# A change to a kernel

A Trainium2 kernel in raw Bass. Each change is traced through the code before it is run; then its result is given, and at the end why.

## The inputs

From the reference program:

~~~python
kernel_name = 'mk_seq_postln_d1_jaxref_r8_f57cc1'
~~~

The reference program's inputs, by name, type and shape:

~~~text
L0_attn_hidden_states: float32 [2, 512, 512]
L0_attn_up_w: float32 [128, 512]
L0_attn_gate_w: float32 [128, 512]
L0_attn_local_point: float32 [128]
L0_attn_local_approx_output: float32 [512, 128]
L0_attn_fuse_weight: float32 [512, 128, 6]
L0_attn_discount_factor: float32 [6]
L0_attn_ffn_gate_w: float32 [1248, 512]
L0_attn_ffn_up_w: float32 [1248, 512]
L0_attn_ffn_down_w: float32 [512, 1248]
L0_ffn_w1: float32 [1376, 512]
L0_ffn_w2: float32 [1376, 512]
L0_ffn_w3: float32 [512, 1376]
~~~

## The kernel

This version passes the check below. Parts that the changes do not touch are left out, as marked.

~~~python
from contextlib import ExitStack
import numpy as np
import concourse.bass as bass
from concourse import mybir
F32 = mybir.dt.float32
F32R = mybir.dt.float32r
I8 = mybir.dt.int8
ALU = mybir.AluOpType
ACT = mybir.ActivationFunctionType
AX_X = mybir.AxisListType.X
P = 128
TOK = 1024
D = 512
DC = D // P
HALF = 512
TT = TOK // P
S = 128
G = 6
F1 = 1248
F2 = 1376
C1 = -(-F1 // P)
C2 = -(-F2 // P)
KEEP_FROM = 5
THD = 2.5
EPS = 1e-5
NR = 4
NL = 2
BLOCK = 64
TINY = 1.1754943508222875e-38
CODE = np.array([-1.0, -0.6961928009986877, -0.5250730514526367, -0.39491748809814453, -0.28444138169288635,
                 -0.18477343022823334, -0.09105003625154495, 0.0, 0.07958029955625534, 0.16093020141124725,
                 0.24611230194568634, 0.33791524171829224, 0.44070982933044434, 0.5626170039176941,
                 0.7229568362236023, 1.0], dtype=np.float32)
BOUND = (CODE[:-1] + CODE[1:]) * np.float32(0.5)
ZERO_CODE = 7
LINES = [(8.0, -2.614500284194946, None, 11),
         (11.721246, 0.033609863, 6, 7), (3.8734622, 0.03419585, 5, 8), (2.2824347, 0.03547603, 4, 9),
         (1.583047, 0.037728466, 3, 10), (1.03987, -0.021664752, 2, 12), (0.79781735, -0.0128265545, 1, 13),
         (0.5849408, -0.0039138836, 0, 14)]
LINES = [(float(np.float32(s)), float(np.float32(b)), low, high) for s, b, low, high in LINES]
NB = len(LINES)
def on_line(x, s, b):
    return float(np.float32(float(x) * s + b))
for s_, b_, low_, high_ in LINES:
    assert on_line(BOUND[high_], s_, b_) <= 0.5 < on_line(np.nextafter(BOUND[high_], np.float32(2)), s_, b_)
    if low_ is not None:
        assert on_line(BOUND[low_], s_, b_) < -0.5 <= on_line(np.nextafter(BOUND[low_], np.float32(2)), s_, b_)
def code_rises():
    up, down = {}, {}
    for rises, order in ((up, CODE), (down, -CODE[::-1])):
        for k in range(len(order) - 1):
            r = np.float32(order[k + 1] - order[k])
            near = (r, np.nextafter(r, np.float32(2)), np.nextafter(r, np.float32(0)))
            rises[k] = float([x for x in near if np.float32(order[k] + x) == order[k + 1]][0])
    return up, {NB * 2 - 2 - k: r for k, r in down.items()}
UP, DOWN = code_rises()
LIMITS = [(0.0 if low is None else -DOWN[low], UP[high]) for _, _, low, high in LINES]
def summed(element):
    total = np.float32(0)
    for (_, _, low, high), (least, most) in zip(LINES, LIMITS):
        above, below = element > BOUND[high], low is not None and element <= BOUND[low]
        total = np.float32(total + np.float32(most if above else least if below else 0))
    return total
for k_, code_ in enumerate(CODE):
    assert summed(BOUND[k_] if k_ < len(BOUND) else np.float32(1)) == code_
UW = 1024
PAIR = 2 * F2
PAIR_BLOCKS = PAIR // BLOCK
ROW_BLOCKS = PAIR_BLOCKS // 2
W3_PARTS = 3
NARROW = ROW_BLOCKS // W3_PARTS
UNITS = C2 + 2 * W3_PARTS
def unit_rows(u):
    return min(P, F2 - u * P) if u < C2 else P
def unit_width(u):
    return UW if u < C2 or (u - C2) % W3_PARTS == 2 else 2 * NARROW * BLOCK
def w3_unit_of(q, c):
    return C2 + W3_PARTS * q + min(2, (2 * c + 2) // NARROW)
STEPS = [(u, k) for _, u, k in sorted((NB * u + 1.8 * k, u, k)
                                      for u in range(UNITS) for k in range(NB))]
FIRST = {u: STEPS.index((u, 0)) for u in range(UNITS)}
LAST = {u: STEPS.index((u, NB - 1)) for u in range(UNITS)}
LEAD = 4
PREP = {u: max(0, FIRST[u] - LEAD) for u in range(UNITS)}
PREPS = {s: [u for u in range(UNITS) if PREP[u] == s] for s in range(len(STEPS))}
START_STEPS, TERM_STEPS, PAIR_STEPS, DOWN_STEPS, TILE_STEPS, FFN_STEPS, LAST_STEPS = 1, 1.6, 2.1, 1.9, 1.3, 2.2, 1.1
TILE_UNTIL = 6
AHEAD = 2
H_SLOTS = 6
H_AHEAD = 4
EARLY = 2
TAIL = 3
NORM_GROUPS = [range(0, 4), range(4, 8)]
def deal():
    done, plan, most = 0, {}, PREP[C2]
    def give(key, upto):
        nonlocal done
        upto = min(most, max(done, int(upto)))
        plan[key] = (done, upto)
        done = upto
    give("start", START_STEPS)
    for m in range(G + 1):
        give(("term", m), START_STEPS + TERM_STEPS * m)
    base = done
    for i in range(2 * C1):
        give(("pair", 1, i), base + PAIR_STEPS * (i + 1))
    base = done
    for f in range(C1 - TAIL):
        give(("down", 1, f), base + DOWN_STEPS * (f + 1))
    base = done
    for t in range(TT):
        give(("tile", t), max(base + TILE_STEPS * min(t + 1, TILE_UNTIL), LAST[0] + 1 if t == 0 else 0))
    base, most = done, len(STEPS)
    for i in range(2 * C2):
        need = LAST[min(i // 2 + 1, C2 - 1)] + 1 if i % 2 == 0 else 0
        if i == 2 * C2 - 2:
            need = LAST[w3_unit_of(0, AHEAD - 1)] + 1
        give(("pair", 2, i), max(base + FFN_STEPS * (i + 1), need))
    base = done
    for n in range(2 * C2):
        ahead = min(n + AHEAD, 2 * C2 - 1)
        give(("down", 2, n), max(base + LAST_STEPS * (n + 1), LAST[w3_unit_of(ahead // C2, ahead % C2)] + 1))
    assert done == len(STEPS)
    return plan
PLAN = deal()
JOBS = ([("pre", 0)] + [("fuse", m) for m in range(G + 1)] + [("in", f) for f in range(C1)]
        + [("out", f) for f in range(C1)] + [("nf4in", f) for f in range(C2)]
        + [("nf4out", n) for n in range(2 * C2)])
JOB = {job: j for j, job in enumerate(JOBS)}
RAW_JOBS = 1 + (G + 1) + 2 * C1
RAW_SLOTS = 5
H_JOBS = [("out", f) for f in range(C1)] + [("nf4out", n) for n in range(2 * C2)]
VECTOR_LO = [("out", f) for f in range(H_AHEAD, C1, 2)]
GPSIMD_LO = [job for job in H_JOBS if job not in VECTOR_LO]
STAGE2 = {job: n for n, job in enumerate([("fuse", m) for m in range(G + 1)] + [("out", f) for f in range(C1)]
                                         + [("nf4out", n) for n in range(2 * C2)])}
SUMS = [(G + 1, 1), (C1, TAIL), (C2, 1), (C2, TAIL)]
ENDS = [stop for n0, (count, tail) in zip([0, G + 1, G + 1 + C1, G + 1 + C1 + C2], SUMS)
        for stop in [(n0 + count - tail, n0 + count)]]
def rows(f, width):
    return min(P, width - f * P)
def job_rows(job):
    kind, f = job
    return P if kind == "fuse" else rows(f, F1) if kind == "out" else rows(f % C2, F2)
def build(nc, xT, xN, w_pre, w_fuse, w_in, w_out, point, discount, w1, w2, w3, ident_in, out):
    with ExitStack() as ctx:
        def sb(name, shape, dt=F32):
            return ctx.enter_context(nc.sbuf_tensor(name, shape, dt))
        def sem(name):
            return ctx.enter_context(nc.semaphore(name))
        x_hi, x_lo = sb("x_hi", [P, DC, TOK], F32R), sb("x_lo", [P, DC, TOK], F32R)
        R = sb("R", [P, TT, D])
        h = sb("h", [P, C2 * TOK])
        w_hi, w_lo = sb("w_hi", [P, 2, 1024], F32R), sb("w_lo", [P, 2, 1024], F32R)
        l_hi, l_lo = sb("l_hi", [P, 2, TOK], F32R), sb("l_lo", [P, 2, TOK], F32R)
        raw = sb("raw", [P, 2 * PAIR])
        Q = sb("Q", [P, C2, UW])
        acc = sb("acc", [P, 2, UW])
        side = sb("side", [P, NR, UW], I8)
        level0 = sb("level0", [P, UW])
        amax, rcp = sb("amax", [P, 4, UW // BLOCK]), sb("rcp", [P, 2, UW // BLOCK])
        ident = sb("ident", [P, P])
        point_sb, disc, fact = sb("point_sb", [P, 1]), sb("disc", [P, G]), sb("fact", [P, G])
        stats, mv = sb("stats", [P, TT, 2, 6]), sb("mv", [P, TT, 2])
        std = sb("std", [P, 5, TT])
        PS = ctx.enter_context(nc.psum_tensor("PS", [P, 8, 512], F32))
        xT_raw = h[:, 0:DC * TOK].rearrange("p (c t) -> p c t", c=DC)
        delta, ta, tb, kept = (h[:, (DC + i) * TOK:(DC + i + 1) * TOK] for i in range(4))
        spare = h[:, (C2 - 1) * TOK:C2 * TOK]
        def level(s):
            if s % NL == 0:
                return level0
            return spare if STEPS[s][0] < C2 else Q[:, 0, :]
        term_tile = [None, ta, tb, ta, tb, ta, tb]
        def w_raw(j):
            return raw[:, (j % RAW_SLOTS) * 1024:(j % RAW_SLOTS) * 1024 + 1024]
        def narrow(j):
            return {"fuse": 2, "out": 2, "nf4out": 4}.get(JOBS[j][0], 1)
        def w_slot(w, j, p, n):
            first = (j // 2) % narrow(j) * (1024 // narrow(j))
            return w[0:p, j % 2, first:first + n]
        h_slots = ([(l_hi[:, i, :], l_lo[:, i, :]) for i in range(2)]
                   + [(x[:, 2 * i, :], x[:, 2 * i + 1, :]) for x in (x_lo, x_hi) for i in range(2)])
        assert len(h_slots) == H_SLOTS
        def job_shape(j):
            kind, f = JOBS[j]
            if kind in ("pre",):
                return P, 2 * DC * P
            if kind == "fuse":
                return P, D
            if kind == "in":
                return P, 2 * DC * rows(f, F1)
            return rows(f, F1), D
# ... lines 194 to 207 left out
        s_lhi = sem("s_lhi")
        s_llo_t = sem("s_llo_t")
        s_llo_h = sem("s_llo_h")
        s_llo_v = sem("s_llo_v")
        s_pre = sem("s_pre")
        s_pre_read = sem("s_pre_read")
        s_t = sem("s_t")
        s_keep = sem("s_keep")
# ... lines 216 to 218 left out
        s_l_used = sem("s_l_used")
# ... lines 220 to 224 left out
        s_nrm = sem("s_nrm")
        s_side = sem("s_side")
        s_level = sem("s_level")
        s_step = sem("s_step")
        s_dq = sem("s_dq")
        s_tr = sem("s_tr")
        s_w3tr = sem("s_w3tr")
        block = ctx.enter_context(nc.Block())
        def wait_stage2(eng, n):
            for i, (first, stop) in enumerate(ENDS):
                if first <= n < stop:
                    eng.wait_ge(s_tile, TT * (i + 1))
                    return
            eng.wait_ge(s_l_used, n + 1 - sum(stop - first for first, stop in ENDS if stop <= n))
        def wait_w_slot(eng, j):
            kind, f = JOBS[j]
            before = j - 2 * narrow(j) if f >= 2 * narrow(j) or narrow(j) == 1 else JOB[kind, f % 2] - 2
            if before < 0:
                return
            kind, f = JOBS[before]
            if kind == "pre":
                eng.wait_ge(s_pre, 2)
            elif kind in ("in", "nf4in"):
                eng.wait_ge(s_pair, 2 * (f + 1) + (2 * C1 if kind == "nf4in" else 0))
            else:
                wait_stage2(eng, STAGE2[JOBS[before]])
        def wait_h_slot(eng, job):
            kind, c = job
            layer = 1 if kind == "out" else 2
            if c >= H_SLOTS:
                wait_stage2(eng, STAGE2[kind, c - H_SLOTS])
            elif c < EARLY:
                eng.wait_ge(s_tile, TT * layer)
            else:
                eng.wait_ge(s_pair, 2 * C1 + (2 * C2 if layer == 2 else 0))
        def pair_bank(layer, i):
            return 2 * ((i + layer - 1) % 3)
        def lo_of_h(eng, ops, job, done):
            p, c = job_rows(job), job[1] % C2
            hi, lo = h_slots[job[1] % H_SLOTS]
            eng.wait_ge(s_lhi, G + 1 + H_JOBS.index(job) + 1)
            wait_h_slot(eng, job)
            ops.tensor_tensor(lo[0:p, :], h[0:p, c * TOK:(c + 1) * TOK], hi[0:p, :].bitcast(F32),
                              ALU.subtract).then_inc(done, 1)
        def unit_count(u):
            return sum(2 if x >= C2 and (x - C2) % W3_PARTS == 2 else 1 for x in range(u + 1))
        def scaled(u):
            return 3 * unit_count(u)
        normalised = quantised = unit_count
        def w3_tile(q):
            return raw[:, q * PAIR:(q + 1) * PAIR]
        def unit_read(u):
            if u < C2:
                return Q[0:unit_rows(u), u, :]
            q, a = divmod(u - C2, W3_PARTS)
            row = ROW_BLOCKS * BLOCK
            if a < 2:
                return w3_tile(q)[:, 0:2 * row].rearrange("p (r n) -> p r n", r=2)[
                    :, :, a * NARROW * BLOCK:(a + 1) * NARROW * BLOCK]
            return w3_tile(q)[:, BLOCK:BLOCK + 2 * row].rearrange("p (r n) -> p r n", r=2)[
                :, :, (2 * NARROW - 1) * BLOCK:]
        def unit_parts(u):
            p = unit_rows(u)
            if u < C2:
                return [(Q[0:p, u, :].rearrange("p (b e) -> p b e", e=BLOCK), 0, UW // BLOCK)]
            q, a = divmod(u - C2, W3_PARTS)
            if a < 2:
                return [(unit_read(u).rearrange("p r (b e) -> p r b e", e=BLOCK), 0, 2 * NARROW)]
            first = w3_tile(q)[:, 2 * NARROW * BLOCK:3 * NARROW * BLOCK]
            second = w3_tile(q)[:, PAIR - (NARROW + 1) * BLOCK:PAIR]
            return [(first.rearrange("p (b e) -> p b e", e=BLOCK), 0, NARROW),
                    (second.rearrange("p (b e) -> p b e", e=BLOCK), NARROW + 1, NARROW + 1)]
        def per_block(t, u, b, n):
            v = t[0:unit_rows(u), u % t.shape[1], b:b + n]
            return v.rearrange("p (r b) -> p r b", r=2) if n == 2 * NARROW else v
        def spread(t, u, b, n):
            v, p = per_block(t, u, b, n), unit_rows(u)
            if n == 2 * NARROW:
                return v.unsqueeze(3).broadcast_to([p, 2, NARROW, BLOCK])
            return v.unsqueeze(2).broadcast_to([p, n, BLOCK])
        def out_bank(q, t):
            return ((4, 5, 0, 1), (2, 3, 4, 5))[q][t // 2]
        def adds(s):
            return sum(1 for x in range(s + 1) if STEPS[x][1] > 0)
        def add_place(u, k):
            return adds(STEPS.index((u, k)))
        @block.sync
        def _(sp):
            def load_job(j):
                kind, f = JOBS[j]
                if j >= RAW_SLOTS:
                    if j == RAW_SLOTS:
                        sp.wait_ge(s_wlo0, 1)
                    else:
                        sp.wait_ge(s_wlo, j - RAW_SLOTS)
                p, n = job_shape(j)
                src = {"pre": lambda: w_pre, "fuse": lambda: w_fuse[f], "in": lambda: w_in[:, f * 1024:f * 1024 + n],
                       "out": lambda: w_out[f * P:f * P + p, :]}[kind]()
                sp.dma_start(w_raw(j)[0:p, 0:n], src).then_inc(s_raw[j % RAW_SLOTS], 16)
            def load_unit(u):
                p = unit_rows(u)
                sp.dma_start(Q[0:p, u, 0:D], w1[u * P:u * P + p, :]).then_inc(s_q[u], 16)
                sp.dma_start(Q[0:p, u, D:2 * D], w2[u * P:u * P + p, :]).then_inc(s_q[u], 16)
            load_job(0)
            for c in range(DC):
                sp.dma_start(xT_raw[:, c, :], xT[:, c, :]).then_inc(s_x[c], 16)
            sp.dma_start(point_sb[:], point).then_inc(s_point, 16)
            sp.dma_start(disc[:], discount.broadcast_to([P, G])).then_inc(s_point, 16)
            load_unit(0)
            load_job(1)
            load_unit(1)
            for j in range(2, RAW_SLOTS):
                load_job(j)
            sp.dma_start(R[:], xN).then_inc(s_R, 16)
            sp.dma_start(ident[:], ident_in).then_inc(s_ident, 16)
            for u in range(2, C2):
                load_unit(u)
            for j in range(RAW_SLOTS, RAW_JOBS):
                load_job(j)
            sp.wait_ge(s_wlo, RAW_JOBS - 1)
            for q in range(2):
                sp.dma_start(w3_tile(q), w3[q * P:(q + 1) * P, :]).then_inc(s_w3[q], 16)
            for t in range(TT):
                sp.wait_ge(s_norm, TT + t + 1)
                sp.dma_start(out[t * P:(t + 1) * P, :], R[:, t, :]).then_inc(s_out, 16)
            sp.wait_ge(s_out, 16 * TT)
        @block.scalar
        def _(act):
            def copy(dst, src, **kw):
                return nc.scalar.activation(dst, src, ACT.Copy, **kw)
            def step_functions(key):
                a, b = PLAN[key]
                for s in range(a, b):
                    u, k = STEPS[s]
                    p, width = unit_rows(u), unit_width(u)
                    if k == 0:
                        act.wait_ge(s_nrm, normalised(u))
                        if u >= C2 and (u - C2) % W3_PARTS == 2:
                            act.wait_ge(s_dq, quantised(u - 2))
                    if s >= NR:
                        act.wait_ge(s_level, s - NR + 1)
                    dst = side[0:p, s % NR, 0:width]
                    if u >= C2:
                        dst = dst.rearrange("p (r n) -> p r n", r=2)
                    nc.scalar.activation(dst, unit_read(u), ACT.Copy, scale=LINES[k][0],
                                         bias=LINES[k][1]).then_inc(s_side, 1)
            def split_raw(j):
                p, n = job_shape(j)
                act.wait_ge(s_raw[j % RAW_SLOTS], 16 * (j // RAW_SLOTS + 1))
                wait_w_slot(act, j)
                copy(w_slot(w_hi, j, p, n), w_raw(j)[0:p, 0:n]).then_inc(s_whi, 1)
            def split_h(job):
                kind, c = job
                p = job_rows(job)
                act.wait_ge(s_h, 2 * (c % C2 + 1) + (2 * C1 if kind == "nf4out" else 0))
                wait_h_slot(act, job)
                c %= C2
                copy(h_slots[job[1] % H_SLOTS][0][0:p, :], h[0:p, c * TOK:(c + 1) * TOK]).then_inc(s_lhi, 1)
            def silu(i, layer):
                f, half, g = i // 2, i % 2, i + (layer - 1) * 2 * C1
                p, bank = rows(f, F1 if layer == 1 else F2), pair_bank(layer, i)
                act.wait_ge(s_pair, g + 1)
                if layer == 2 and i == 0:
                    act.wait_ge(s_llo_h, sum(1 for kind, _ in GPSIMD_LO if kind == "out"))
                nc.scalar.activation(h[0:p, f * TOK + half * HALF:f * TOK + (half + 1) * HALF], PS[0:p, bank, :],
                                     ACT.Silu).then_inc(s_silu, 1)
            def root_of_variance(layer, group):
                act.wait_ge(s_ln, layer * len(NORM_GROUPS) + NORM_GROUPS.index(group) + 1)
                a, b = group[0], group[-1] + 1
                nc.scalar.activation(std[:, 1, a:b], std[:, 0, a:b], ACT.Sqrt).then_inc(s_sqrt, 1)
# ... lines 395 to 415 left out
            for i in range(2 * C1):
# ... lines 417 to 419 left out
                silu(i, 1)
                if i % 2 == 1 and 1 <= i // 2 <= EARLY:
                    split_h(("out", i // 2 - 1))
            for f in range(C1):
# ... lines 424 to 429 left out
                if f < C1 - TAIL:
                    step_functions(("down", 1, f))
            for group in NORM_GROUPS:
                for t in group:
                    step_functions(("tile", t))
                root_of_variance(0, group)
            def split_nf4(f):
                j, m = JOB["nf4in", f], rows(f, F2)
                act.wait_ge(s_tr, f + 1)
                wait_w_slot(act, j)
                copy(w_slot(w_hi, j, P, 2 * DC * m).rearrange("p (c m) -> p c m", m=m),
                     PS[:, 6:8, :].rearrange("p b (c m) -> p (b c) m", m=P)[:, :, 0:m]).then_inc(s_whi, 1)
# ... lines 442 to 447 left out
            def split_w3(n):
                j, p = JOB["nf4out", n], rows(n % C2, F2)
                act.wait_ge(s_w3tr, n + 1)
                wait_w_slot(act, j)
                copy(w_slot(w_hi, j, p, 2 * P).rearrange("p (j r) -> p r j", r=2),
                     PS[0:p, 6 + n % 2, 0:2 * P].rearrange("p (r j) -> p r j", r=2)).then_inc(s_whi, 1)
            for i in range(2 * C2):
                step_functions(("pair", 2, i))
                if i == 2 * C2 - 1:
                    split_w3(0)
                silu(i, 2)
                if i % 2 == 0 and i // 2 + 1 < C2:
                    split_nf4(i // 2 + 1)
                if i % 2 == 1 and 1 <= i // 2 <= EARLY:
                    split_h(("nf4out", i // 2 - 1))
            for n in range(1, AHEAD):
                split_w3(n)
            for n in range(2 * C2):
                for c in range(EARLY, H_AHEAD) if n == 0 else []:
                    split_h(("nf4out", c))
                if n + H_AHEAD < 2 * C2:
                    split_h(("nf4out", n + H_AHEAD))
                step_functions(("down", 2, n))
                if n + AHEAD < 2 * C2:
                    split_w3(n + AHEAD)
            for group in NORM_GROUPS:
                root_of_variance(1, group)
        @block.vector
        def _(dve):
            v = nc.vector
            small = [0]
            def link(ins):
                small[0] += 1
                ins.then_inc(s_st, 1)
                dve.wait_ge(s_st, small[0])
            def scales(u):
                p, done = unit_rows(u), scaled(u - 1)
                if u < C2:
                    dve.wait_ge(s_q[u], 32)
                else:
                    dve.wait_ge(s_w3[(u - C2) // W3_PARTS], 16)
                parts = unit_parts(u)
                if u >= 4:
                    dve.wait_ge(s_dq, quantised(u - 4))
                for blocks, b, n in parts:
                    v.tensor_reduce(per_block(amax, u, b, n), blocks, AX_X, ALU.max,
                                    apply_absolute_value=True).then_inc(s_prep, 1)
                if u >= 2:
                    dve.wait_ge(s_nrm, normalised(u - 2))
                for i, (_, b, n) in enumerate(parts):
                    dve.wait_ge(s_prep, done + i + 1)
                    v.tensor_scalar(rcp[0:p, u % 2, b:b + n], amax[0:p, u % 4, b:b + n], TINY, None,
                                    ALU.max).then_inc(s_prep, 1)
                for i, (_, b, n) in enumerate(parts):
                    dve.wait_ge(s_prep, done + len(parts) + i + 1)
                    v.reciprocal(rcp[0:p, u % 2, b:b + n], rcp[0:p, u % 2, b:b + n]).then_inc(s_prep, 1)
            def set_level(s):
                u, k = STEPS[s]
                p, width = unit_rows(u), unit_width(u)
                dve.wait_ge(s_side, s + 1)
                if k == 0:
                    if u >= 2:
                        dve.wait_ge(s_dq, quantised(u - 2))
                    dst = acc[0:p, u % 2, 0:width]
                else:
                    if s >= NL:
                        dve.wait_ge(s_step, adds(s - NL))
                    if u >= C2 and s % NL == 1:
                        dve.wait_ge(s_tr, 1)
                    dst = level(s)[0:p, 0:width]
                v.tensor_scalar(dst, side[0:p, s % NR, 0:width], LIMITS[k][1], LIMITS[k][0], ALU.min,
                                ALU.max).then_inc(s_level, 1)
            def add_level(s):
                u, k = STEPS[s]
                if k > 0:
                    p, width = unit_rows(u), unit_width(u)
                    sum_ = acc[0:p, u % 2, 0:width]
                    dve.wait_ge(s_level, s + 1)
                    if k > 1:
                        dve.wait_ge(s_step, add_place(u, k - 1))
                    v.tensor_tensor(sum_, level(s)[0:p, 0:width], sum_, ALU.add).then_inc(s_step, 1)
            def add_steps(key):
                a, b = PLAN[key]
                for s in range(a, b):
                    for u in PREPS[s]:
                        scales(u)
                    set_level(s)
                    if s > a:
                        add_level(s - 1)
                if b > a:
                    add_level(b - 1)
            def gate_times_up(i, layer):
                f, half, g = i // 2, i % 2, i + (layer - 1) * 2 * C1
                p, bank = rows(f, F1 if layer == 1 else F2), pair_bank(layer, i)
                hv = h[0:p, f * TOK + half * HALF:f * TOK + (half + 1) * HALF]
                dve.wait_ge(s_silu, g + 1)
                v.tensor_tensor(hv, PS[0:p, bank + 1, :], hv, ALU.mult).then_inc(s_h, 1)
            def add_tiles(n0, tiles):
                for t in tiles:
                    dve.wait_ge(s_tile, n0 + t + 1)
                    v.tensor_tensor(R[:, t, :], PS[:, t, :], R[:, t, :], ALU.add).then_inc(s_y, 1)
            def statistics(t, part, cols, added):
                dve.wait_ge(s_y, added)
                v.bn_stats(stats[:, t, part, :], R[:, t, cols]).then_inc(s_st, 1)
                small[0] += 1
            def normalise(group, parts, asked):
                a, b = group[0], group[-1] + 1
                dve.wait_ge(s_st, small[0])
                for t in group:
                    v.bn_aggr(mv[:, t, :], stats[:, t, 0:parts, :]).then_inc(s_st, 1)
                small[0] += len(group)
                dve.wait_ge(s_st, small[0])
                var, root, inv, tmp, tmp2 = (std[:, r, a:b] for r in range(5))
                v.tensor_scalar(var, mv[:, a:b, 1], EPS, None, ALU.add).then_inc(s_ln, 1)
                dve.wait_ge(s_sqrt, asked)
                link(v.reciprocal(inv, root))
                link(v.tensor_tensor(tmp, inv, inv, ALU.mult))
                link(v.scalar_tensor_tensor(tmp2, tmp, -0.5, var, ALU.mult, ALU.mult))
                link(v.scalar_tensor_tensor(tmp, tmp2, 1.5, inv, ALU.add, ALU.mult))
                for t in group:
                    v.tensor_scalar(R[:, t, :], R[:, t, :], mv[:, t, 0:1], std[:, 3, t:t + 1], ALU.subtract,
                                    ALU.mult).then_inc(s_norm, 1)
            p0, n0 = job_shape(0)
            dve.wait_ge(s_whi, 1)
            v.tensor_tensor(w_slot(w_lo, 0, p0, n0), w_raw(0)[0:p0, 0:n0], w_slot(w_hi, 0, p0, n0).bitcast(F32),
                            ALU.subtract).then_inc(s_wlo0, 1)
            for c in range(DC):
                dve.wait_ge(s_xh, c + 1)
                v.tensor_tensor(x_lo[:, c, :], xT_raw[:, c, :], x_hi[:, c, :].bitcast(F32),
                                ALU.subtract).then_inc(s_xl, 1)
            add_steps("start")
            dve.wait_ge(s_point, 32)
            dve.wait_ge(s_pre, 1)
            v.tensor_scalar(delta, PS[:, 2:4, :].rearrange("p b n -> p (b n)"), point_sb[:, 0:1], None,
                            ALU.subtract).then_inc(s_pre_read, 1)
            up = PS[:, 0:2, :].rearrange("p b n -> p (b n)")
            for m in range(G + 1):
                if m == 0:
                    dve.wait_ge(s_lhi, 1)
                    v.tensor_tensor(l_lo[:, 0, :], up, l_hi[:, 0, :].bitcast(F32), ALU.subtract).then_inc(s_llo_t, 1)
                    dve.wait_ge(s_pre_read, 1)
                    v.tensor_tensor(ta, up, delta, ALU.mult).then_inc(s_t, 1)
                    dve.wait_ge(s_t, 1)
                    v.scalar_tensor_tensor(kept, delta, THD, delta, ALU.is_le, ALU.mult).then_inc(s_keep, 1)
                    add_steps(("term", 0))
                    continue
                if m == 2:
                    dve.wait_ge(s_keep, 1)
                    v.scalar_tensor_tensor(kept, delta, -THD, kept, ALU.is_ge, ALU.mult).then_inc(s_keep, 1)
                if m < G:
                    dve.wait_ge(s_t, m)
                    if m >= 2:
                        dve.wait_ge(s_lhi, m)
                    if m + 1 == KEEP_FROM:
                        dve.wait_ge(s_keep, 2)
                    v.tensor_tensor(term_tile[m + 1], term_tile[m], kept if m + 1 == KEEP_FROM else delta,
                                    ALU.mult).then_inc(s_t, 1)
                dve.wait_ge(s_lhi, m + 1)
                if m == 1:
                    dve.wait_ge(s_fact, 1)
                if m >= 2:
                    wait_stage2(dve, m - 2)
                v.scalar_tensor_tensor(l_lo[:, m % 2, :], term_tile[m], fact[:, m - 1:m],
                                       l_hi[:, m % 2, :].bitcast(F32), ALU.mult, ALU.subtract).then_inc(s_llo_t, 1)
                add_steps(("term", m))
            dve.wait_ge(s_R, 16)
            add_tiles(0, range(TT))
            for i in range(2 * C1):
                add_steps(("pair", 1, i))
                gate_times_up(i, 1)
            for f in range(C1 - TAIL):
                add_steps(("down", 1, f))
                if ("out", f + H_AHEAD) in VECTOR_LO:
                    lo_of_h(dve, v, ("out", f + H_AHEAD), s_llo_v)
            dve.wait_ge(s_y, TT)
            for g_, group in enumerate(NORM_GROUPS):
                for t in group:
                    add_steps(("tile", t))
                    add_tiles(TT, [t])
                    statistics(t, 0, slice(0, D), TT + t + 1)
                normalise(group, 1, g_ + 1)
            def lo_nf4(f):
                j, m = JOB["nf4in", f], rows(f, F2)
                n = 2 * DC * m
                dve.wait_ge(s_whi, j + 1)
                wait_w_slot(dve, j)
                v.tensor_tensor(w_slot(w_lo, j, P, n).rearrange("p (c m) -> p c m", m=m),
                                PS[:, 6:8, :].rearrange("p b (c m) -> p (b c) m", m=P)[:, :, 0:m],
                                w_slot(w_hi, j, P, n).bitcast(F32).rearrange("p (c m) -> p c m", m=m),
                                ALU.subtract).then_inc(s_wlo4, 1)
            for t in range(TT):
                if t == 6:
                    lo_nf4(0)
                dve.wait_ge(s_xh, DC + t + 1)
                v.tensor_tensor(x_lo[:, :, t * P:(t + 1) * P],
                                PS[:, t % 6, :].rearrange("p (c t) -> p c t", c=DC),
                                x_hi[:, :, t * P:(t + 1) * P].bitcast(F32), ALU.subtract).then_inc(s_xl, 1)
            def lo_w3(n):
                j, p = JOB["nf4out", n], rows(n % C2, F2)
                dve.wait_ge(s_whi, j + 1)
                wait_w_slot(dve, j)
                v.tensor_tensor(w_slot(w_lo, j, p, 2 * P).rearrange("p (j r) -> p r j", r=2),
                                PS[0:p, 6 + n % 2, 0:2 * P].rearrange("p (r j) -> p r j", r=2),
                                w_slot(w_hi, j, p, 2 * P).bitcast(F32).rearrange("p (j r) -> p r j", r=2),
                                ALU.subtract).then_inc(s_wlo4, 1)
            for i in range(2 * C2):
                add_steps(("pair", 2, i))
                if i == 2 * C2 - 1:
                    lo_w3(0)
                gate_times_up(i, 2)
                if i % 2 == 0 and i // 2 + 1 < C2:
                    lo_nf4(i // 2 + 1)
            for n in range(1, AHEAD):
                lo_w3(n)
            def add_columns(q, b):
                cols = slice(q * 2 * P, (q + 1) * 2 * P)
                dve.wait_ge(s_tile, TT * (2 + q) + 2 * b + 2)
                rv = R[:, 2 * b:2 * b + 2, cols]
                v.tensor_tensor(rv, PS[:, out_bank(q, 2 * b), :].rearrange("p (t n) -> p t n", t=2), rv,
                                ALU.add).then_inc(s_y, 1)
            for n in range(2 * C2):
                if n == C2:
                    for b in range(TT // 2):
                        add_columns(0, b)
                add_steps(("down", 2, n))
                if n + AHEAD < 2 * C2:
                    lo_w3(n + AHEAD)
                if C2 < n <= C2 + TT // 2:
                    for t in (2 * (n - C2 - 1), 2 * (n - C2 - 1) + 1):
                        statistics(t, 0, slice(0, 2 * P), 2 * TT + t // 2 + 1)
            for g_, group in enumerate(NORM_GROUPS):
                for b in range(group[0] // 2, group[-1] // 2 + 1):
                    add_columns(1, b)
                    for t in (2 * b, 2 * b + 1):
                        statistics(t, 1, slice(2 * P, 4 * P), 2 * TT + TT // 2 + b + 1)
                normalise(group, 2, len(NORM_GROUPS) + g_ + 1)
        @block.gpsimd
        def _(pool):
            g = nc.gpsimd
            def scale_units(key):
                a, b = PLAN[key]
                for s in range(a, b):
                    for u in PREPS[s]:
                        pool.wait_ge(s_prep, scaled(u))
                        for blocks, b0, n in unit_parts(u):
                            g.tensor_tensor(blocks, blocks, spread(rcp, u, b0, n), ALU.mult).then_inc(s_nrm, 1)
                    u, k = STEPS[s]
                    if k == NB - 1:
                        pool.wait_ge(s_step, adds(s))
                        for blocks, b0, n in unit_parts(u):
                            codes = acc[0:unit_rows(u), u % 2, b0 * BLOCK:(b0 + n) * BLOCK]
                            codes = (codes.rearrange("p (r b e) -> p r b e", r=2, e=BLOCK) if n == 2 * NARROW
                                     else codes.rearrange("p (b e) -> p b e", e=BLOCK))
                            g.tensor_tensor(blocks, codes, spread(amax, u, b0, n), ALU.mult).then_inc(s_dq, 1)
            def lo_raw(j):
                p, n = job_shape(j)
                pool.wait_ge(s_whi, j + 1)
                wait_w_slot(pool, j)
                g.tensor_tensor(w_slot(w_lo, j, p, n), w_raw(j)[0:p, 0:n], w_slot(w_hi, j, p, n).bitcast(F32),
                                ALU.subtract).then_inc(s_wlo, 1)
            scale_units("start")
            for m in range(G + 1):
                lo_raw(JOB["fuse", m])
                scale_units(("term", m))
            lo_raw(JOB["in", 0])
            for i in range(2 * C1):
                if i % 2 == 0:
                    lo_raw(JOB["in", 0] + i // 2 + 1)
                scale_units(("pair", 1, i))
                if i % 2 == 1 and 1 <= i // 2 <= EARLY:
                    lo_of_h(pool, g, ("out", i // 2 - 1), s_llo_h)
            for f in range(C1):
                if f > 0:
                    lo_raw(JOB["out", f])
                for c in range(EARLY, H_AHEAD + 1) if f == 0 else [f + H_AHEAD]:
                    if ("out", c) in GPSIMD_LO:
                        lo_of_h(pool, g, ("out", c), s_llo_h)
                if f < C1 - TAIL:
                    scale_units(("down", 1, f))
            for t in range(TT):
                scale_units(("tile", t))
            for i in range(2 * C2):
                scale_units(("pair", 2, i))
                if i % 2 == 1 and 1 <= i // 2 <= EARLY:
                    lo_of_h(pool, g, ("nf4out", i // 2 - 1), s_llo_h)
            for n in range(2 * C2):
                for c in range(EARLY, H_AHEAD + 1) if n == 0 else [n + H_AHEAD]:
                    if ("nf4out", c) in GPSIMD_LO:
                        lo_of_h(pool, g, ("nf4out", c), s_llo_h)
                scale_units(("down", 2, n))
        @block.tensor
        def _(pe):
            t_ = nc.tensor
            def product(dst, a_hi, a_lo, b_hi, b_lo, start, stop, shared=False):
                t_.matmul(dst, a_hi, b_hi, start=start, stop=False, skip_group_check=shared)
                t_.matmul(dst, a_hi, b_lo, start=False, stop=False, skip_group_check=shared)
                return t_.matmul(dst, a_lo, b_hi, start=False, stop=stop, skip_group_check=shared)
            def wait_job(j):
                kind, f = JOBS[j]
                pe.wait_ge(s_whi, j + 1)
                if kind in ("nf4in", "nf4out"):
                    pe.wait_ge(s_wlo4, f + 1 + (C2 if kind == "nf4out" else 0))
                elif j == 0:
                    pe.wait_ge(s_wlo0, 1)
                else:
                    pe.wait_ge(s_wlo, j)
            def project(j, kind, half, bank, m):
                wh = w_hi[:, j % 2, 0:2 * DC * m].rearrange("p (g c m) -> p g c m", g=2, c=DC)
                wl = w_lo[:, j % 2, 0:2 * DC * m].rearrange("p (g c m) -> p g c m", g=2, c=DC)
                for c in range(DC):
                    xs = slice(half * HALF, (half + 1) * HALF)
                    last = product(PS[0:m, bank, :], wh[:, kind, c, :], wl[:, kind, c, :], x_hi[:, c, xs],
                                   x_lo[:, c, xs], c == 0, c == DC - 1)
                return last
# ... lines 762 to 775 left out
            def operands(job):
# ... lines 777 to 779 left out
                if kind == "fuse":
                    pe.wait_ge(s_lhi, f + 1)
                    pe.wait_ge(s_llo_t, f + 1)
                    hi, lo = l_hi[:, f % 2, :], l_lo[:, f % 2, :]
                else:
# ... lines 785 to 788 left out
                    hi, lo = (x[0:p, :] for x in h_slots[f % H_SLOTS])
                width = 2 * P if kind == "nf4out" else D
                return hi, lo, w_slot(w_hi, j, p, width), w_slot(w_lo, j, p, width)
            def stage2_tile(job, ops, t, first, last):
                hi, lo, wh, wl = ops
                kind, f = job
                ts = slice(t * P, (t + 1) * P)
                if kind != "nf4out":
                    return product(PS[:, t, :], hi[:, ts], lo[:, ts], wh, wl, first, last)
                dst = PS[:, out_bank(f // C2, t), (t % 2) * 2 * P:(t % 2 + 1) * 2 * P]
                return product(dst, hi[:, ts], lo[:, ts], wh, wl, first and t % 2 == 0, last, True)
            def stage2(job, first=False, last=False, order=range(TT), wait={}):
                ops = operands(job)
                for t in order:
                    if t in wait:
                        pe.wait_ge(*wait[t])
                    ins = stage2_tile(job, ops, t, first, last)
                    if last:
                        ins.then_inc(s_tile, 1)
                    elif t == order[-1]:
                        ins.then_inc(s_l_used, 1)
            def stage2_end(jobs, t, ops):
                for job, o in zip(jobs, ops):
                    ins = stage2_tile(job, o, t, False, job == jobs[-1])
                ins.then_inc(s_tile, 1)
            def transpose_nf4(f):
                m = rows(f, F2)
                pe.wait_ge(s_dq, quantised(f))
                if f >= 1:
                    pe.wait_ge(s_wlo4, f)
                for g_ in range(2):
                    for c in range(DC):
                        last = t_.transpose(PS[:, 6 + g_, c * P:c * P + m],
                                            Q[0:m, f, g_ * D + c * P:g_ * D + (c + 1) * P], ident[0:m, 0:m])
                last.then_inc(s_tr, 1)
            wait_job(0)
            wh0 = w_hi[:, 0, :].rearrange("p (g c m) -> p g c m", g=2, c=DC)
# ... lines 826 to 854 left out
            def transpose_x(t):
                pe.wait_ge(s_norm, t + 1)
                if t >= 6:
                    pe.wait_ge(s_xl, DC + t - 5)
                for c in range(DC):
                    last = t_.transpose(PS[:, t % 6, c * P:(c + 1) * P], R[:, t, c * P:(c + 1) * P], ident[:])
                last.then_inc(s_xtr, 1)
# ... lines 862 to 875 left out
            def transpose_w3(n):
                q, c = divmod(n, C2)
                m = rows(c, F2)
                pe.wait_ge(s_dq, quantised(w3_unit_of(q, c)))
                pe.wait_ge(s_wlo4, C2 + (n - 1 if n >= 2 else 0))
                for r in range(2):
                    last = t_.transpose(PS[0:m, 6 + n % 2, r * P:(r + 1) * P],
                                        w3_tile(q)[:, r * F2 + c * P:r * F2 + c * P + m], ident[:])
                last.then_inc(s_w3tr, 1)
            for i in range(2 * C2):
                pair(i, 2, JOB["nf4in", i // 2])
                if i % 2 == 0 and i // 2 + 1 < C2:
                    transpose_nf4(i // 2 + 1)
                if i == 2 * C2 - 2:
                    for n in range(2):
                        transpose_w3(n)
            for n in range(2, AHEAD):
                transpose_w3(n)
            jobs = [("nf4out", n) for n in range(2 * C2 - TAIL, 2 * C2)]
            for n in range(2 * C2 - TAIL):
# ... lines 896 to 899 left out
                stage2(("nf4out", n), first=n % C2 == 0, last=n == C2 - 1, wait=wait if n % C2 == 0 else {})
                if n + AHEAD < 2 * C2:
                    transpose_w3(n + AHEAD)
            for n in range(2 * C2 - TAIL + AHEAD, 2 * C2):
                transpose_w3(n)
            ops = [operands(job) for job in jobs]
            for t in range(TT):
                stage2_end(jobs, t, ops)
def kernel(L0_attn_hidden_states, L0_attn_up_w, L0_attn_gate_w, L0_attn_local_point, L0_attn_local_approx_output,
# ... lines 909 to 912 left out
    def a(t):
        return np.asarray(t)
    def chunks_in(*ws):
        width = ws[0].shape[0]
        parts = []
        for f in range(-(-width // P)):
            m = min(P, width - f * P)
            both = np.stack([w[f * P:f * P + m].reshape(m, DC, P) for w in ws])
            parts.append(both.transpose(3, 0, 2, 1).reshape(P, 2 * DC * m))
        return np.ascontiguousarray(np.concatenate(parts, axis=1))
# ... lines 923 to 941 left out
    args = {name: nc.dram_tensor(name, v.shape, mybir.dt.from_np(v.dtype), kind="ExternalInput").ap()
            for name, v in arrays.items()}
    out = nc.dram_tensor("out", (TOK, D), F32, kind="ExternalOutput").ap()
# ... lines 945 to 948 left out
~~~

## The check

Each version is built for the chip and then run in the instruction-level simulator with its race detector on. The run must end, and the outputs must be finite and agree with the reference within bounds. A version can fail by a data race, a semaphore race, a deadlock, NaN or inf, wrong values, a read of memory that it has not written, or a refusal by the build. The simulator fills memory that was never written with NaN and refuses most reads of bytes that still belong to an earlier tile. The race detector takes semaphore waits and drains, with what follows from them, as order. Queue order serves between TensorE's matmuls and transposes, except in the row-tile case below; on another engine it does not order a compute instruction's write after an earlier compute instruction's read, whatever the distance. It also counts as data races, when nothing orders them, two engines on one PSUM bank and 32-partition quadrant, reads included; two matmuls from different row tiles of one tiling mode into one bank and quadrant; and two Pool instructions in which different Q7 cores both read or both write the same 16 partitions, the cores being counted from each operand's start partition. A wait on an engine's compute instruction covers its earlier compute instructions. Most reads of SBUF or PSUM bytes last written under another tensor's name are refused, padding included.

## Change 1, to the kernel above

~~~diff
--- before.py
+++ after.py
@@ -25,6 +25,7 @@
 EPS = 1e-5
 NR = 4
 NL = 2
+DQ_AFTER = 2
 BLOCK = 64
 TINY = 1.1754943508222875e-38
 CODE = np.array([-1.0, -0.6961928009986877, -0.5250730514526367, -0.39491748809814453, -0.28444138169288635,
@@ -109,17 +110,17 @@
         give(("down", 1, f), base + DOWN_STEPS * (f + 1))
     base = done
     for t in range(TT):
-        give(("tile", t), max(base + TILE_STEPS * min(t + 1, TILE_UNTIL), LAST[0] + 1 if t == 0 else 0))
+        give(("tile", t), max(base + TILE_STEPS * min(t + 1, TILE_UNTIL), LAST[0] + 1 + DQ_AFTER if t == 0 else 0))
     base, most = done, len(STEPS)
     for i in range(2 * C2):
-        need = LAST[min(i // 2 + 1, C2 - 1)] + 1 if i % 2 == 0 else 0
+        need = LAST[min(i // 2 + 1, C2 - 1)] + 1 + DQ_AFTER if i % 2 == 0 else 0
         if i == 2 * C2 - 2:
-            need = LAST[w3_unit_of(0, AHEAD - 1)] + 1
+            need = LAST[w3_unit_of(0, AHEAD - 1)] + 1 + DQ_AFTER
         give(("pair", 2, i), max(base + FFN_STEPS * (i + 1), need))
     base = done
     for n in range(2 * C2):
         ahead = min(n + AHEAD, 2 * C2 - 1)
-        give(("down", 2, n), max(base + LAST_STEPS * (n + 1), LAST[w3_unit_of(ahead // C2, ahead % C2)] + 1))
+        give(("down", 2, n), max(base + LAST_STEPS * (n + 1), LAST[w3_unit_of(ahead // C2, ahead % C2)] + 1 + DQ_AFTER))
     assert done == len(STEPS)
     return plan
 PLAN = deal()
@@ -501,41 +502,20 @@
                 for i, (_, b, n) in enumerate(parts):
                     dve.wait_ge(s_prep, done + len(parts) + i + 1)
                     v.reciprocal(rcp[0:p, u % 2, b:b + n], rcp[0:p, u % 2, b:b + n]).then_inc(s_prep, 1)
-            def set_level(s):
-                u, k = STEPS[s]
-                p, width = unit_rows(u), unit_width(u)
-                dve.wait_ge(s_side, s + 1)
-                if k == 0:
-                    if u >= 2:
-                        dve.wait_ge(s_dq, quantised(u - 2))
-                    dst = acc[0:p, u % 2, 0:width]
-                else:
-                    if s >= NL:
-                        dve.wait_ge(s_step, adds(s - NL))
-                    if u >= C2 and s % NL == 1:
-                        dve.wait_ge(s_tr, 1)
-                    dst = level(s)[0:p, 0:width]
-                v.tensor_scalar(dst, side[0:p, s % NR, 0:width], LIMITS[k][1], LIMITS[k][0], ALU.min,
-                                ALU.max).then_inc(s_level, 1)
-            def add_level(s):
-                u, k = STEPS[s]
-                if k > 0:
+            def add_steps(key):
+                a, b = PLAN[key]
+                for s in range(a, b):
+                    for u in PREPS[s]:
+                        scales(u)
+                    u, k = STEPS[s]
+                    if k == 0:
+                        continue
                     p, width = unit_rows(u), unit_width(u)
                     sum_ = acc[0:p, u % 2, 0:width]
                     dve.wait_ge(s_level, s + 1)
                     if k > 1:
                         dve.wait_ge(s_step, add_place(u, k - 1))
                     v.tensor_tensor(sum_, level(s)[0:p, 0:width], sum_, ALU.add).then_inc(s_step, 1)
-            def add_steps(key):
-                a, b = PLAN[key]
-                for s in range(a, b):
-                    for u in PREPS[s]:
-                        scales(u)
-                    set_level(s)
-                    if s > a:
-                        add_level(s - 1)
-                if b > a:
-                    add_level(b - 1)
             def gate_times_up(i, layer):
                 f, half, g = i // 2, i % 2, i + (layer - 1) * 2 * C1
                 p, bank = rows(f, F1 if layer == 1 else F2), pair_bank(layer, i)
@@ -598,6 +578,7 @@
                     dve.wait_ge(s_t, m)
                     if m >= 2:
                         dve.wait_ge(s_lhi, m)
+                        dve.wait_ge(s_llo_t, m)
                     if m + 1 == KEEP_FROM:
                         dve.wait_ge(s_keep, 2)
                     v.tensor_tensor(term_tile[m + 1], term_tile[m], kept if m + 1 == KEEP_FROM else delta,
@@ -684,21 +665,44 @@
         @block.gpsimd
         def _(pool):
             g = nc.gpsimd
+            def set_level(s):
+                u, k = STEPS[s]
+                p, width = unit_rows(u), unit_width(u)
+                pool.wait_ge(s_side, s + 1)
+                if k == 0:
+                    if u >= 2:
+                        pool.wait_ge(s_dq, quantised(u - 2))
+                    dst = acc[0:p, u % 2, 0:width]
+                else:
+                    if s >= NL:
+                        pool.wait_ge(s_step, adds(s - NL))
+                    if u >= C2 and s % NL == 1:
+                        pool.wait_ge(s_tr, 1)
+                    dst = level(s)[0:p, 0:width]
+                g.tensor_scalar(dst, side[0:p, s % NR, 0:width], LIMITS[k][1], LIMITS[k][0], ALU.min,
+                                ALU.max).then_inc(s_level, 1)
             def scale_units(key):
                 a, b = PLAN[key]
                 for s in range(a, b):
+                    if s - DQ_AFTER >= 0:
+                        dequantise(s - DQ_AFTER)
                     for u in PREPS[s]:
                         pool.wait_ge(s_prep, scaled(u))
                         for blocks, b0, n in unit_parts(u):
                             g.tensor_tensor(blocks, blocks, spread(rcp, u, b0, n), ALU.mult).then_inc(s_nrm, 1)
-                    u, k = STEPS[s]
-                    if k == NB - 1:
-                        pool.wait_ge(s_step, adds(s))
-                        for blocks, b0, n in unit_parts(u):
-                            codes = acc[0:unit_rows(u), u % 2, b0 * BLOCK:(b0 + n) * BLOCK]
-                            codes = (codes.rearrange("p (r b e) -> p r b e", r=2, e=BLOCK) if n == 2 * NARROW
-                                     else codes.rearrange("p (b e) -> p b e", e=BLOCK))
-                            g.tensor_tensor(blocks, codes, spread(amax, u, b0, n), ALU.mult).then_inc(s_dq, 1)
+                    set_level(s)
+                    if s == len(STEPS) - 1:
+                        for x in range(s - DQ_AFTER + 1, s + 1):
+                            dequantise(x)
+            def dequantise(s):
+                u, k = STEPS[s]
+                if k == NB - 1:
+                    pool.wait_ge(s_step, adds(s))
+                    for blocks, b0, n in unit_parts(u):
+                        codes = acc[0:unit_rows(u), u % 2, b0 * BLOCK:(b0 + n) * BLOCK]
+                        codes = (codes.rearrange("p (r b e) -> p r b e", r=2, e=BLOCK) if n == 2 * NARROW
+                                 else codes.rearrange("p (b e) -> p b e", e=BLOCK))
+                        g.tensor_tensor(blocks, codes, spread(amax, u, b0, n), ALU.mult).then_inc(s_dq, 1)
             def lo_raw(j):
                 p, n = job_shape(j)
                 pool.wait_ge(s_whi, j + 1)
~~~

### Trace

1. Hunks in order.
 - New constant `DQ_AFTER = 2`.
 - `deal()`: the needs for `("tile",0)`, `("pair",2,i)` and `("down",2,n)` rise by 2.
 - Vector: `set_level`, `add_level` and the old `add_steps` go; the new `add_steps` runs scales(u), then the add for k > 0, waiting s_level and s_step.
 - Vector term loop: new `dve.wait_ge(s_llo_t, m)` for m >= 2.
 - Pool: `set_level` arrives (reads side, writes acc, level0, spare, Q[:,0]; increments s_level); dequantisation of step s moves to trip s+2, with a flush at the last step.

2. Can Pool wait on itself? `set_level` with k == 0 waits `s_dq >= quantised(u - 2)`, which Pool itself increments. STEPS sorts by 8u + 1.8k. (u-2,7) has key 8u-3.4; (u-1,3) has 8u-2.6; (u-1,4) has 8u-0.8; (u,0) has 8u. So FIRST[u] = LAST[u-2] + 3, and `dequantise(s - DQ_AFTER)` runs it at trip LAST+2, one trip before (u,0). For u = 2 that is dequantise on the trip of (1,4). The gap of 3 covers the delay of 2.

3. First trips. s = 0: Vector does scales(0), Pool normalises and then waits s_side >= 1, ACT waits s_nrm >= 1 and supplies it, and set_level(0) writes acc[0]. Vector skips the add for k = 0. s = 1, (0,1): scales(1) on Vector, Pool normalises unit 1, set_level writes spare, and Vector waits s_level >= 2. s = 2: Pool waits adds(0) = 0. s = 3: adds(1) = 1, given by Vector's trip 1. Vector's add s needs Pool's level s, and Pool's level s needs only adds through s-2, so no cycle forms.

4. Last trip. At s = len-1 Pool runs dequantise(len-3) first, then the flush does len-2 and len-1, each waiting adds Vector issues in the same key. Each LAST is dequantised once. For the plan, LAST+3 makes trip LAST+2 part of the key; a cap at len is met by the flush. `assert done == len(STEPS)` still holds, since the final need exceeds len and is capped.

5. Consumers of the later s_dq. transpose_nf4(i//2+1) follows pair(i), and the even key has LAST+3. transpose_w3(0) and (1) fall under i = 20's need; transpose_w3(n+2) under `("down",2,n)`. ACT's wait of quantised(u-2) for a third w3 unit at FIRST[u] is met on Pool trip FIRST[u]-1. scales(u) waits quantised(u-4) at FIRST[u]-4, many trips after LAST[u-4]+2. No consumer runs ahead of its producer.

6. Does Pool's other work close a cycle now that Vector's adds depend on it? In `("pair",1,i)`, for even i from 2 to 16, Pool first does lo_raw of in-job i//2+1, which waits s_whi and s_pair >= 2*(i//2); the gates those pairs need come earlier on Vector. ACT's step s waits s_level >= s-3, so it may run up to four steps ahead of Pool, against two or three per key. ACT's order in lines 395–429 is left out. In `down 1`, Pool at f waits at most stage 2 of out f-4 and f-2; out 4, 6 and 8 come from Vector after keys 0, 2 and 4. Pool at f = 8 needs out 4, written after key 0: satisfied. In `down 2`, n+4 waits stage 2 of n-2, and PE then waits s_dq from key n-2 or earlier. The printed lines show progress.

7. Are acc and level ordered? acc is overwritten at k = 0 after s_dq of u-2, which followed its adds. For k = 1, Vector's s_level >= s+1 covers the k = 0 Pool write, an earlier instruction of the same engine. A level slot is rewritten after `s_step >= adds(s - NL)`, covering its last reader; if step s-2 had k = 0, the count still covers s-4. side[s%4] is rewritten by ACT after s_level >= s-3.

8. Could spare clash with layer 2's h chunk 10? silu(20) follows PE's pair(20), which needs unit 10's transposes, hence s_dq of unit 10, hence adds(LAST[10]). All u < 11 steps are earlier. Q[:,0] as a level needs s_tr >= 1; PE had waited for unit 0's Pool write before transposing. Both reuses are ordered.

9. The removed Vector waits on its own set_level covered every earlier Vector instruction; s_level now proves much less. Which Vector pairs leaned on it?
 - term tiles: at m = 2, ta is rewritten after l_lo(1) read it. The new wait s_llo_t >= 2 covers m = 0 and m = 1, already issued; at m = 5, 5 covers l_lo(4). m = 1 writes tb for the first time.
 - kept: s_keep 1 and 2. delta: s_pre_read. l_lo slots: wait_stage2(m-2).
 - chunks 4–7 reused by silu and gate: PE waited s_llo_t for all seven before the pairs, and that covers the delta multiplies.
 - R: s_y TT before the second add; statistics wait s_y; normalise waits s_st and links its chain. Layer 2's mv, std and R writes come after PE consumed every s_norm.
 - amax and rcp: s_dq(u-4) and s_nrm(u-2), both after Pool waited s_prep. acc adds: s_step of the previous k.
 - lo_of_h reads of h: PE reads that lo before the later pairs.
The one exposed pair is the one given a wait.

10. New Pool against Pool pairs: dequantise reads acc and set_level writes it, joined by s_dq; prep and dequantise on Q[u] are joined through s_side, s_level and s_step. All operands start at partition 0, so cores match partitions. amax is held until s_dq(u-4), so the later dequantise is safe.

11. Legality: Pool tensor_scalar reads int8 SBUF and writes fp32 SBUF, with two immediates and no PSUM operand. The Trainium skill does not say which dtypes Pool's tensor_scalar takes, a small remaining doubt. `dequantise` is defined before the first call of scale_units. s_level has one incrementer, Pool.

12. Values: min, max and add order are unchanged, so the sums agree with the earlier version. The riskiest new access is Pool's k = 0 write into acc, closed by `pool.wait_ge(s_dq, quantised(u - 2))` with one trip to spare; next is ta/tb, closed by the s_llo_t wait. No fault was found, so the forecast is a pass, with the hidden ACT order as the residual risk.

Verdict before the run: it passes the check (chance of passing: 83 in 100).

### Result

The version passed the check. It also gave the right result on a Trainium2 chip.

## Why change 1 passed

A near version failed with a data race:

~~~text
RaceCondition: Single-core race (core 0)
WRITE(h) without proper synchronization with prior op READ(h) which is DVE instruction #25, but this WRITE is only synchronized with DVE instructions through #24.
[cut]
~~~

From that version to this one:

~~~diff
--- before.py
+++ after.py
@@ -579,4 +579,5 @@
                     if m >= 2:
                         dve.wait_ge(s_lhi, m)
+                        dve.wait_ge(s_llo_t, m)
                     if m + 1 == KEEP_FROM:
                         dve.wait_ge(s_keep, 2)
~~~

The removed Vector `set_level` also ordered the term tiles: `add_level` waited `s_level` for a Vector instruction issued after the l_lo read. With `s_level` now coming from Pool, that cover is gone.

Term m = 3 reads ta (`term_tile[3]`) in its l_lo `scalar_tensor_tensor`; m = 4 overwrites ta as `term_tile[5]`. At m = 4 `dve.wait_ge(s_t, m)` reaches only m = 3's multiply, issued just before that l_lo. Counting Vector compute instructions from 1 gives the multiply as 24 and l_lo(3) as 25, matching "#25" and "through #24". The message does not print the writer, so m = 4's multiply is the likely one.

The key ("term", 3) holds only step 4, (0, 4), whose add waits for step 3's add, before l_lo(3). Earlier trips are covered by accident: at m = 2 by the `s_prep` waits of scales(1), at m = 3 by the add of step 3 waiting on that of step 2. m = 5 would be open like m = 4 (not run).

`dve.wait_ge(s_llo_t, m)` at m = 4 needs four l_lo completions, m = 0 to 3, which closes it. The deciding rule is the checker's, as stated: queue order outside TensorE does not order a compute instruction's write after an earlier compute instruction's read.

The trace in hindsight. The forecast was right. Step 9 decided it: it asked which Vector pairs leaned on the removed waits, named the ta/tb rewrite and closed it with `s_llo_t`. Its m = 2 example is already covered by `s_prep` in scales(1); the pairs needing the wait are m = 4 and m = 5, and its "5 covers l_lo(4)" recounts correctly. The gap of 3 between LAST[u-2] and FIRST[u] recounts too (10 to 13 for u = 2). One detail of step 4 is wrong: steps len-3 and len-2 are (16, 5) and (16, 6), so `dequantise` does nothing and waits for nothing there, and only the call for len-1 waits for adds; its conclusion stands. 

Step 6 rested partly on the left-out ACT order, and step 11 left open whether Pool's `tensor_scalar` takes int8 input. The passing run settles both for this kernel, and the right result on the chip supports them there.

To carry over. When a producer moves off an engine, list what that engine's waits on its own later instructions also ordered, and check each reused buffer on every trip, since unrelated waits may cover some trips and not others.
